# A change to a kernel

A Trainium2 kernel in raw Bass. Each change is traced through the code before it is run; then its result is given, and at the end why.

## The inputs

The reference program's inputs, by name, type and shape:

~~~text
x: float32 [8, 512, 256]
ctx_1024: float32 [8, 1024, 256]
mask_1x1xSxS2_bk1: bool [1, 1, 512, 1024]
L0_xattn_w_q: float32 [256, 1024]
L0_xattn_w_k: float32 [256, 1024]
L0_xattn_w_v: float32 [256, 1024]
L0_xattn_w_o: float32 [1024, 256]
L0_ffn_kernel: float32 [256, 256]
L0_ffn_bias: float32 [256]
L0_ffn_a: float32 [256, 16]
L0_ffn_b: float32 [16, 256]
~~~

## The kernel

This version passes the check below. Parts that the changes do not touch are left out, as marked.

~~~python
import concourse.bass as bass
from concourse import mybir
from contextlib import ExitStack
fp32 = mybir.dt.float32
fp16 = mybir.dt.float16
i32 = mybir.dt.int32
u8 = mybir.dt.uint8
ALU = mybir.AluOpType
ACT = mybir.ActivationFunctionType
AX = mybir.AxisListType
P = 128
EPS = 1e-5
QMAX = 7.0
ROUND = 1.5 * 2.0 ** 23
LOWEST = -3.0e38
MASKED = -1.0e30
WINDOW = 160
REST = WINDOW - P
GROUP = P // REST
WS = 64.0
def xattn_ffn(nc, x, ctx_in, mask, w_q, w_k, w_v, w_o, kern, bias, lora_a, lora_b, out):
    B, S, D = x.shape
    K = ctx_in.shape[1]
    HD = w_q.shape[1]
    DH = 64
    H = HD // DH
    R = lora_a.shape[1]
    ST, KT, DT, HT = S // P, K // P, D // P, HD // P
    NG = H // GROUP
    PV_BEHIND, HALF_BUFS, TURN_BUFS = 3, 3, 4
    SCALE = DH ** -0.5
    F_EXP = SCALE / (WS * WS)
    x_v = x.rearrange("b (t p) d -> b p t d", p=P)
# ... lines 34 to 40 left out
    with es:
        def sb(name, shape, dt=fp32):
            return es.enter_context(nc.sbuf_tensor(name, shape, dt))
        def sem(name):
            return es.enter_context(nc.semaphore(name))
        ident = sb("ident", [P, P])
# ... lines 47 to 49 left out
        ffn_w = sb("ffn_w", [P, DT, D])
        ffn_t = sb("ffn_t", [P, DT, D])
        ffn_scale = sb("ffn_scale", [P, 4])
        a_sb = sb("a_sb", [P, DT, R])
        aT = sb("aT", [R, D])
        b_sb = sb("b_sb", [R, D])
        bias_row = sb("bias_row", [1, D])
        bias_all = sb("bias_all", [P, D])
        mask_u8 = sb("mask_u8", [P, ST, K], u8)[:, :, :]
        flag = sb("flag", [P, 1], i32)
        span = sb("span", [P, 20])
        batch_row = sb("batch_row", [P, B, 2])
        key_rows = sb("key_rows", [P, B, 2], i32)
        wait_slot = sb("wait_slot", [P, 1])
        ARENA = 186 * 1024
        arena = sb("arena", [P, ARENA // 4])
        class Layout:
            def __init__(self):
                self.at = 0
            def take(self, shape, dt=fp32):
                n = 1
                for s in shape:
                    n *= s
                words = n if dt in (fp32, i32) else n // 2
                a = arena[:, self.at:self.at + words]
                self.at += words
                assert self.at * 4 <= ARENA, self.at * 4
                if dt != fp32:
                    a = a.bitcast(dt)
                names = [f"a{i}" for i in range(len(shape))]
                if len(shape) == 1:
                    return a
                return a.rearrange(f"p ({' '.join(names)}) -> p {' '.join(names)}",
                                   **{m: s for m, s in zip(names[1:], shape[1:])})
# ... lines 84 to 112 left out
        g_x2T = g.take([DT, P])
        g_y = g.take([2, D])
        f = Layout()
        f_q = [f.take([2, HT, S], fp16) for _ in range(2)]
        f_raw = Layout()
        raw_q = f_raw.take([DT * HD])
        f_raw.at = f.at // 2
        raw_k, raw_v = f_raw.take([DT * HD]), f_raw.take([DT * HD])
        w_hi = [f.take([DT * HD], fp16) for _ in range(4)]
        w_lo = [f.take([DT * HD], fp16) for _ in range(4)]
        f_ffn_hi = f.take([DT, D], fp16)
        f_ffn_lo = f.take([DT, D], fp16)
        c_in = [f.take([D]) for _ in range(2)]
        c_rest = f.take([D])
        x_in = f.take([ST, D])
        xn = f.take([ST, D])
        xT_hi = f.take([DT, S], fp16)
        xT_lo = f.take([DT, S], fp16)
# ... lines 131 to 137 left out
        vr = [f.take([H, DH + 1], fp16) for _ in range(2)]
        vs_hi = f.take([H, DH + 1], fp16)
        vs_lo = f.take([H, DH + 1], fp16)
# ... lines 141 to 147 stand in the diff
        counts = an.take([K], fp16)
        scratch = an.take([K], fp16)
        probs = [f.take([GROUP, WINDOW]) for _ in range(2)]
        p_half = [f.take([3, GROUP, P], fp16) for _ in range(HALF_BUFS)]
        pT = [f.take([3, GROUP, P], fp16) for _ in range(TURN_BUFS)]
        neg_max = [f.take([GROUP]) for _ in range(2)]
        inv_sum = [f.take([GROUP]) for _ in range(2)]
# ... lines 155 to 160 stand in the diff
        x1b = [f.take([D]) for _ in range(2)]
        x2 = f.take([D])
        x2T_hi = f.take([DT, P], fp16)
# ... lines 164 to 174 left out
        t_var = f.take([1])
        t_minus = f.take([1])
# ... lines 177 to 183 stand in the diff
        gp_t = ps_b[0:2]
        gp_o, gp_w = ps_b[2], ps_b[3]
        p_scores = [ps_a[:, i, :].rearrange("p (i n) -> p i n", i=2) for i in range(2)]
        p_max = [p_scores[i][:, 0, 2 * WINDOW:2 * WINDOW + GROUP] for i in range(2)]
        p_out = ps_b[0]
        p_lora, p_bias = ps_b[0], ps_a[:, 1, 512:1024]
        p_item = ps_b[1:4]
        p_max_row, p_max_all = ps_a[0:1, 0, 0:P], ps_a[:, 0, 512:513]
        ident_made = sem("ident_made")
        consts_made = sem("consts_made")
        w_loaded = sem("w_loaded")
        ffn_loaded = sem("ffn_loaded")
        mask_loaded = sem("mask_loaded")
        mask_cast = sem("mask_cast")
        counted = sem("counted")
        setup_dve = sem("setup_dve")
        ffn_max_part = sem("ffn_max_part")
# ... lines 201 to 203 left out
        ffn_max_all = sem("ffn_max_all")
        aT_made = sem("aT_made")
        aT_copied = sem("aT_copied")
# ... lines 207 to 212 stand in the diff
        g_ones = sem("g_ones")
        gx_loaded = sem("gx_loaded")
# ... lines 215 to 238 left out
        raw_loaded = [sem(f"raw_loaded{i}") for i in range(4)]
        split_hi = sem("split_hi")
        split_lo = [sem(f"split_lo{i}") for i in range(4)]
        scaled = sem("scaled")
        ffn_split = sem("ffn_split")
        ffn_steps = sem("ffn_steps")
        keep_made = sem("keep_made")
        x_loaded = sem("x_loaded")
        gathered = [sem(f"gathered{i}") for i in range(2)]
        rest_gathered = sem("rest_gathered")
# ... lines 249 to 253 left out
        xn_made = sem("xn_made")
        item_made = sem("item_made")
        item_hi = sem("item_hi")
        item_done = sem("item_done")
# ... lines 258 to 303 left out
        NS = ST * NG
        NT = B * ST
        LAST = B * NS
        SLOTS = LAST + 3 * NG
        LANES = 3
        QUADS = B // GROUP
        PROJ = [["c", "x0"], [], ["x1"], ["k0", "k1"],
                ["k2", "k3"], [], ["q0"], ["q1"],
                ["q2", "q3"], [], ["q4"], ["q5"],
                ["q6", "q7"], [], ["v0"], ["v1"]]
# ... lines 314 to 321 stand in the diff
            if k % (NS * GROUP) // NS == 2 and k < LAST - GROUP * NS and k % NS in QUAD_ITEMS:
# ... lines 323 to 346 left out
        class Start:
# ... lines 348 to 350 left out
            hi_item = item
# ... lines 352 to 382 stand in the diff
                return ALL_PROJ.index("h") + 1
            k = (quad * GROUP - 2) * NS + next(u for u in QUAD_ITEMS if QUAD_ITEMS[u] == "h")
            return items_at[k] + slot_items(k)[0].index("h") + 1
        def values_ready(batch):
            quad = batch // GROUP
            if quad == 0:
                return ALL_PROJ.index("r1") + 1
# ... lines 390 to 397 stand in the diff
                    sp.wait_ge(pv_made, k - TURN_BUFS + 1)
                sp.dma_start_transpose(
                    pT[k % TURN_BUFS].rearrange("p i h q -> p (i h) q"),
                    p_half[k % HALF_BUFS].rearrange("p i h q -> p (i h q)")).then_inc(turned[k % TURN_BUFS], 16)
            def rest_values(batch):
                sp.wait_ge(item_done, values_ready(batch))
# ... lines 404 to 408 left out
            def slot(s):
# ... lines 410 to 420 left out
                if s.g == 2 and 0 <= tile < NT:
                    if tile >= 2:
                        sp.wait_ge(t_var_made, tile - 1)
                    sp.dma_start(x_res[:, tile % 2], xt_v[tile]).then_inc(res_loaded[tile % 2], 16)
                tile = s.k // NG - 3
                if s.g == 3 and 0 <= tile:
                    sp.wait_ge(out_made, tile + 1)
                    sp.dma_start(outt_v[tile], y[:, tile % 2]).then_inc(out_stored[tile % 2], 16)
            for k in range(SLOTS):
# ... lines 430 to 446 stand in the diff
                pool.wait_ge(ln_pow_made, n - 1)
                nc.gpsimd.tensor_tensor(ln_shift, ln_minus, ln_rstd, ALU.mult).then_inc(ln_rstd_made, 1)
            def rest_parts(i):
                return p_half[i][:, 2].rearrange("p e (c k) -> p e c k", c=P // REST)
            def split_probs(k):
                pool.wait_ge(exp_made, k + 1)
                if k >= HALF_BUFS:
                    old = k - HALF_BUFS
                    pool.wait_ge(turned[old % TURN_BUFS], 16 * (old // TURN_BUFS + 1))
                main, rest = probs[k % 2][:, :, 0:P], probs[k % 2][:, :, P:WINDOW]
                hi_main, lo_main = p_half[k % HALF_BUFS][:, 0], p_half[k % HALF_BUFS][:, 1]
                rests = rest_parts(k % HALF_BUFS)
                nc.gpsimd.tensor_copy(hi_main, main).then_inc(p_hi_made, 1)
                nc.gpsimd.tensor_copy(rests[:, :, 0:2, :], rest.unsqueeze(2).broadcast_to([P, GROUP, 2, REST])) \
                    .then_inc(p_hi_made, 1)
                pool.wait_ge(p_hi_made, 2 * k + 1)
# ... lines 463 to 478 stand in the diff
                    pool.wait_ge(t_var_made, tile + 1)
                    nc.gpsimd.tensor_tensor(t_rstd, t_var, neg_half[:, 0:1], ALU.pow).then_inc(t_pow_made, 1)
                    pool.wait_ge(t_pow_made, tile + 1)
                    nc.gpsimd.tensor_tensor(t_shift, t_minus, t_rstd, ALU.mult).then_inc(t_rstd_made, 1)
                    nc.gpsimd.tensor_tensor(x1b[tile % 2], x1, bias_all[:, :], ALU.add).then_inc(x1b_made, 1)
                if s.u == 1 and s.norm_ahead:
                    pool.wait_ge(item_made, ALL_PROJ.index("c") + 1 if s.batch == 0 else items_at[s.k - 1 - NS] + 1)
                    gather(s.batch + 2)
                if s.u == 2 and s.batch % GROUP == 1 and s.batch < B - GROUP:
                    pool.wait_ge(item_made, rest_ready(s.batch))
                    gather_rest(s.batch // GROUP + 1)
                if s.u == 11 and s.norm_ahead:
# ... lines 491 to 496 stand in the diff
                kind, j = name[0], int(name[1:] or 0)
                act.wait_ge(item_made, s.item(i, 1))
                bank = p_item[s.bank(i)]
# ... lines 500 to 515 left out
                elif kind == "v":
                    n = H // 2
                    ins = nc.scalar.activation(v_hi[par][:, n * j:n * (j + 1), 0:DH],
                                               bank[:, :].rearrange("p (h d) -> p h d", h=n), ACT.Copy,
                                               scale=span[:, KEEP:KEEP + 1])
                elif kind == "r":
# ... lines 522 to 525 left out
                    ins = nc.scalar.activation(vs_hi[:, n * j:n * (j + 1), 0:DH],
                                               bank[:, :].rearrange("p (h d) -> p h d", h=n), ACT.Copy,
                                               scale=span[:, REST_KEEP:REST_KEEP + 1])
# ... lines 529 to 531 left out
            def exps(k):
                act.wait_ge(max_made, k + 1)
                if k >= 2:
                    act.wait_ge(p_lo_made, k - 1)
                for h in range(GROUP):
                    ins = nc.scalar.activation(probs[k % 2][:, h, :],
                                               p_scores[k % 2][:, h % 2, h // 2 * WINDOW:(h // 2 + 1) * WINDOW],
                                               ACT.Exp, bias=neg_max[k % 2][:, h:h + 1], scale=F_EXP)
                ins.then_inc(exp_made, 1)
            def norm_apply(t, n):
                act.wait_ge(ln_rstd_made, n)
                nc.scalar.activation(xn[:, t, :], x_in[:, t, :], ACT.Identity, bias=ln_shift[:, t:t + 1],
                                     scale=ln_rstd[:, t:t + 1]).then_inc(xn_made, 1)
            def tail_item(s, i, name):
                act.wait_ge(item_made, s.item(i, 1))
                bank = p_item[s.bank(i)]
                if name == "n":
                    ins = nc.scalar.activation(x2T_hi.rearrange("p t q -> p (t q)"), bank[:, 0:D], ACT.Copy)
                else:
                    m = slice(HT // 2 * int(name[1]), HT // 2 * (int(name[1]) + 1))
# ... lines 552 to 577 stand in the diff
                    if name in SPLIT:
# ... lines 579 to 583 left out
        def fast_dve(dve):
            links = [0]
            def link(ins):
                links[0] += 1
                ins.then_inc(f_chain, 1)
                dve.wait_ge(f_chain, links[0])
# ... lines 590 to 604 left out
            def item(s, i, name):
# ... lines 606 to 638 left out
                ins.then_inc(item_done, 1)
            def maxima(k):
                dve.wait_ge(scored, k + 1)
                link(nc.vector.tensor_reduce(
                    p_max[k % 2].rearrange("p (i e) -> p e i", e=2),
                    p_scores[k % 2][:, :, 0:2 * WINDOW].rearrange("p e (i k) -> p e i k", i=2), AX.X, ALU.max,
# ... lines 645 to 664 stand in the diff
                        nc.vector.memset(vr[par][REST * (GROUP - 1):P], 0.0)
                    nc.vector.memset(vs_lo[:, :, DH], 0.0)
                    nc.vector.tensor_scalar(vs_hi[:, :, DH], ones_h[:, 0:H], span[:, REST_KEEP:REST_KEEP + 1], None,
# ... lines 668 to 676 stand in the diff
                    split_before = sum(other in SPLIT for other, _ in s.late[:i - len(s.proj)])
                    dve.wait_ge(item_hi, s.hi_item(len(s.proj) + split_before, 1))
                else:
                    dve.wait_ge(item_made, s.item(i, 1))
# ... lines 681 to 707 left out
            def slot(s):
# ... lines 709 to 719 left out
                first = 1
# ... lines 721 to 728 stand in the diff
                    for i, (name, tile) in enumerate(b.late):
# ... lines 730 to 737 left out
        def fast_pe(pe):
            def wt(i, half):
                return (w_hi, w_lo)[half][i].rearrange("p (t n) -> p t n", t=HT if i == 3 else DT)
            def halves(dst, terms, first=True, last=True):
                n = 3 * len(terms)
                for j, (a_hi, a_lo, b_hi, b_lo) in enumerate(terms):
                    for i, (a, c) in enumerate(((a_hi, b_hi), (a_hi, b_lo), (a_lo, b_hi))):
                        at = 3 * j + i
# ... lines 746 to 751 left out
            def item(s, i, name):
# ... lines 753 to 768 left out
                elif kind == "k":
                    a, z = K_TILES * j, K_TILES * (j + 1)
                    for m in range(a, z):
                        cols = slice(m * P, (m + 1) * P)
# ... lines 773 to 775 left out
                elif kind == "q":
                    cols = slice(j * P, (j + 1) * P)
                    mm = halves(bank[:, :], [(wt(0, 0)[:, d, cols], wt(0, 1)[:, d, cols], xT_hi[:, d, :],
                                              xT_lo[:, d, :]) for d in range(DT)])
                else:
                    high, low = (cT_hi, cT_lo) if kind == "v" else (rT_hi, rT_lo)
                    cols = slice(j * 512, (j + 1) * 512)
# ... lines 783 to 791 left out
            def scores(k):
                par, t, grp = k // NS % 2, k % NS // NG, k % NG
                if t == 0:
# ... lines 795 to 800 stand in the diff
                        for e in range(2):
                            own = slice(e * DH, (e + 1) * DH)
# ... lines 803 to 806 left out
                mm.then_inc(scored, 1)
# ... lines 808 to 813 stand in the diff
                    pe.wait_ge(attn_made, k)
                turn, cols = pT[k % TURN_BUFS], DH + 1
# ... lines 816 to 819 left out
                    mm = nc.tensor.matmul(dst, turn[:, 2, e, :], vr[par][:, h, :], start=False, stop=True)
# ... lines 821 to 827 stand in the diff
                if name == "k0":
                    pe.wait_ge(item_done, ALL_PROJ.index("c") + 1)
                item(start, i, name)
# ... lines 831 to 837 stand in the diff
                bank = claim(s, i)
# ... lines 839 to 871 left out
                slot(Slot(k))
# ... lines 873 to 882 stand in the diff
            after_setup(sp)
            for w, src in ((wq, w_q), (wk, w_k), (wv, w_v), (wo, w_o)):
                sp.dma_start(w, src.rearrange("(t p) n -> p t n", p=P)).then_inc(w_loaded, 16)
            with sp.Fori(0, B) as b:
                sp.wait_ge(y_made, b * ST + 1)
                sp.dma_start(g_x[:, :, :], x_v[b]).then_inc(gx_loaded, 16)
                sp.dma_start(g_c[:, :, :], ctx_v[b]).then_inc(gc_loaded, 16)
# ... lines 890 to 942 left out
                def link(ins, apart=False):
                    chain[0] += 1
                    ins.then_inc(g_dve, 1)
                    dve.wait_ge(g_dve, base + chain[0])
                    if apart:
                        nc.vector.memset(wait_slot[:, :], 0.0)
# ... lines 949 to 1123 left out
        def _(sp):
            sp.dma_start(mask_u8[:, :, :], mask_v).then_inc(mask_loaded, 16)
            sp.dma_start(x_in, x_v[0]).then_inc(x_loaded, 16)
# ... lines 1127 to 1132 stand in the diff
            nc.gpsimd.memset(ident[:, :], 0.0).then_inc(ident_made, 1)
            pool.wait_ge(ident_made, 1)
            nc.gpsimd.affine_select(out=ident[:, :], in_=ident[:, :], compare_op=ALU.not_equal, fill=1.0, base=0,
                                    pattern=[[-1, P]], channel_multiplier=1).then_inc(ident_made, 1)
            nc.gpsimd.memset(ones_row[:, :], 1.0).then_inc(consts_made, 1)
            nc.gpsimd.memset(ones_h[:, :], 1.0).then_inc(consts_made, 1)
            nc.gpsimd.memset(neg_half[:, :], -0.5).then_inc(consts_made, 1)
            nc.gpsimd.iota(key_no, pattern=[[1, K]], base=0, channel_multiplier=0,
                           allow_small_or_imprecise_dtypes=True).then_inc(consts_made, 1)
            nc.gpsimd.iota(key_left, pattern=[[-1, K]], base=K, channel_multiplier=0,
                           allow_small_or_imprecise_dtypes=True).then_inc(consts_made, 1)
            nc.gpsimd.iota(batch_row[:, :, :], pattern=[[K, B], [0, 2]], base=0, channel_multiplier=0,
                           allow_small_or_imprecise_dtypes=True).then_inc(consts_made, 1)
            nc.gpsimd.iota(span[:, SLOT:SLOT + 1], pattern=[[0, 1]], base=0, channel_multiplier=1,
                           allow_small_or_imprecise_dtypes=True).then_inc(consts_made, 1)
# ... lines 1148 to 1154 stand in the diff
            act.dma_start(ffn_w[:, :, :], kern.rearrange("(t p) n -> p t n", p=P)).then_inc(ffn_loaded, 16)
            act.dma_start(a_sb[:, :, :], lora_a.rearrange("(t p) r -> p t r", p=P)).then_inc(ffn_loaded, 16)
            act.dma_start(b_sb[:, :], lora_b).then_inc(ffn_loaded, 16)
            act.dma_start(bias_row[:, :], bias.rearrange("(o n) -> o n", o=1)).then_inc(ffn_loaded, 16)
# ... lines 1159 to 1183 stand in the diff
            steps = [0]
            def link(ins):
                steps[0] += 1
                ins.then_inc(setup_dve, 1)
                dve.wait_ge(setup_dve, steps[0])
# ... lines 1189 to 1191 left out
            dve.wait_ge(x_loaded, 16)
            for t in range(ST):
                ins = nc.vector.bn_stats(ln_stats[:, t, :], x_in[:, t, :])
            link(ins)
            for t in range(ST):
# ... lines 1197 to 1264 stand in the diff
        @block.tensor
        def _(pe):
            pe.wait_ge(consts_made, 7)
# ... lines 1268 to 1272 left out
            mm.then_inc(counted, 1)
            pe.wait_ge(ident_made, 2)
            pe.wait_ge(ffn_loaded, 64)
# ... lines 1276 to 1281 stand in the diff
                                      start=True, stop=True)
# ... lines 1283 to 1308 stand in the diff
_OUTS = [((8, 512, 256), 'float32')]
# ... lines 1310 to 1327 left out
~~~

## The check

Each version is built for the chip and then run in the instruction-level simulator with its race detector on. The run must end, and the outputs must be finite and agree with the reference within bounds. A version can fail by a data race, a semaphore race, a deadlock, NaN or inf, wrong values, a read of memory that it has not written, or a refusal by the build. The simulator fills memory that was never written with NaN and refuses most reads of bytes that still belong to an earlier tile. The race detector takes semaphore waits and drains, with what follows from them, as order. Queue order serves between TensorE's matmuls and transposes, except in the row-tile case below; on another engine it does not order a compute instruction's write after an earlier compute instruction's read, whatever the distance. It also counts as data races, when nothing orders them, two engines on one PSUM bank and 32-partition quadrant, reads included; two matmuls from different row tiles of one tiling mode into one bank and quadrant; and two Pool instructions in which different Q7 cores both read or both write the same 16 partitions, the cores being counted from each operand's start partition. A wait on an engine's compute instruction covers its earlier compute instructions. Most reads of SBUF or PSUM bytes last written under another tensor's name are refused, padding included.

## Change 1, to the kernel above

~~~diff
--- before.py
+++ after.py
@@ -141,7 +141,6 @@
         an = Layout()
         an.at = f.at
         mask_h = an.take([ST, K], fp16)
-        masked = an.take([K], fp16)
         penalty = an.take([K], fp16)
         key_no = an.take([K], fp16)
         key_left = an.take([K], fp16)
@@ -155,6 +154,9 @@
         f_raw.at = f.at
         raw_w = [raw_q, raw_k, raw_v, f_raw.take([DT * HD])]
         attn = [f.take([HD]) for _ in range(2)]
+        lora_at = Layout()
+        lora_at.at = f.at
+        lora = lora_at.take([DT, D])
         oT_hi = f.take([HT, P], fp16)
         oT_lo = f.take([HT, P], fp16)
         x1 = f.take([D])
@@ -177,7 +179,7 @@
         t_rstd = f.take([1])
         t_shift = f.take([1])
         MIXED, FIRST, END, START, T0, T1, T2, SLOT, HEAD = 0, 1, 2, 3, 4, 5, 6, 8, 10
-        KEEP, REST_KEEP, REST_ROW = 11, 12, 13
+        KEEP, REST_KEEP, REST_ROW, LEAD = 11, 12, 13, 14
         ps_a = es.enter_context(nc.psum_tensor("ps_a", [P, 2, 1024], fp32))
         gp_s = ps_a
         ps_b = [es.enter_context(nc.psum_tensor(f"ps_b{i}", [P, 512], fp32)) for i in range(4)]
@@ -207,6 +209,8 @@
         lora_made = sem("lora_made")
         bias_made = sem("bias_made")
         bias_copied = sem("bias_copied")
+        lora_copied = sem("lora_copied")
+        rows_made = sem("rows_made")
         setup_done = sem("setup_done")
         ffn_made = sem("ffn_made")
         g_setup = sem("g_setup")
@@ -314,8 +318,8 @@
         QUAD_ITEMS = {5: "h", 7: "r0", 11: "r1"}
         LATE = [[("n", 3)], [("w", 2)], [("f", 3), ("o0", 1)], [("o1", 1)]]
         K_TILES = 2
-        EARLY = ["x0", "x1", "q0", "q1", "q2"]
-        ALL_PROJ = EARLY + ["q3", "q4", "q5", "h", "c", "q6", "k0", "k1", "q7", "k2", "k3", "v0", "v1", "r0", "r1"]
+        AHEAD = ["x0", "x1"] + [f"q{i}" for i in range(6)]
+        ALL_PROJ = AHEAD + ["h", "c", "q6", "k0", "k1", "q7", "k2", "k3", "v0", "v1", "r0", "r1"]
         SPLIT = ("o0", "o1", "n")
         def slot_items(k):
             proj = list(PROJ[k % NS]) if k < LAST - NS else []
@@ -352,31 +356,30 @@
             def bank(self, i):
                 return i % LANES
         W_ORDER = (0, 1, 2, 3)
-        SCALED_ORDER = (0, 2, 3)
         def split_low(eng, i):
-            eng.wait_ge(scaled, SCALED_ORDER.index(i) + 1)
+            eng.wait_ge(scaled, W_ORDER.index(i) + 1)
             eng.tensor_tensor(w_lo[i], raw_w[i], w_hi[i], ALU.subtract).then_inc(split_lo[i], 1)
-        ffn_link = [0]
+        def split_low_part(eng, i, part):
+            def cols(w):
+                return w.rearrange("p (t n) -> p t n", t=DT)[:, :, part * HD // 2:(part + 1) * HD // 2]
+            eng.wait_ge(scaled, W_ORDER.index(i) + 1)
+            eng.tensor_tensor(cols(w_lo[i]), cols(raw_w[i]), cols(w_hi[i]), ALU.subtract).then_inc(split_lo[i], 1)
         def ffn_grid(dve):
-            def link(ins):
-                ffn_link[0] += 1
+            def link(ins, done):
                 ins.then_inc(ffn_steps, 1)
-                dve.wait_ge(ffn_steps, ffn_link[0])
+                dve.wait_ge(ffn_steps, done)
             dve.wait_ge(ffn_max_all, 1)
-            link(nc.vector.tensor_scalar(ffn_scale[:, 2:3], ffn_scale[:, 1:2], 1.0 / QMAX, None, ALU.mult))
-            link(nc.vector.reciprocal(ffn_scale[:, 3:4], ffn_scale[:, 2:3]))
-            link(nc.vector.tensor_scalar(ffn_t[:, :, :], ffn_w[:, :, :], ffn_scale[:, 3:4], ROUND, ALU.mult, ALU.add))
+            link(nc.vector.tensor_scalar(ffn_scale[:, 2:3], ffn_scale[:, 1:2], 1.0 / QMAX, None, ALU.mult), 1)
+            link(nc.vector.reciprocal(ffn_scale[:, 3:4], ffn_scale[:, 2:3]), 2)
+            link(nc.vector.tensor_scalar(ffn_t[:, :, :], ffn_w[:, :, :], ffn_scale[:, 3:4], ROUND, ALU.mult, ALU.add), 3)
         def ffn_weights(dve):
-            def link(ins):
-                ffn_link[0] += 1
+            def link(ins, done):
                 ins.then_inc(ffn_steps, 1)
-                dve.wait_ge(ffn_steps, ffn_link[0])
-            link(nc.vector.tensor_scalar(ffn_w[:, :, :], ffn_t[:, :, :], ROUND, QMAX, ALU.subtract, ALU.min))
-            link(nc.vector.tensor_scalar(ffn_t[:, :, :], ffn_w[:, :, :], -8.0, ffn_scale[:, 2:3], ALU.max, ALU.mult))
-            dve.wait_ge(lora_made, 1)
-            link(nc.vector.tensor_tensor(ffn_w[:, :, :], ffn_t[:, :, :],
-                                         p_lora[:, :].rearrange("p (t n) -> p t n", t=DT), ALU.add))
-            dve.sem_inc(ffn_made, 1)
+                dve.wait_ge(ffn_steps, done)
+            link(nc.vector.tensor_scalar(ffn_w[:, :, :], ffn_t[:, :, :], ROUND, QMAX, ALU.subtract, ALU.min), 4)
+            link(nc.vector.tensor_scalar(ffn_t[:, :, :], ffn_w[:, :, :], -8.0, ffn_scale[:, 2:3], ALU.max, ALU.mult), 5)
+            dve.wait_ge(lora_copied, 1)
+            nc.vector.tensor_tensor(ffn_w[:, :, :], ffn_t[:, :, :], lora, ALU.add).then_inc(ffn_made, 1)
         def rest_ready(batch):
             quad = batch // GROUP
             if quad == 0:
@@ -390,8 +393,6 @@
             k = (quad * GROUP - 2) * NS + next(u for u in QUAD_ITEMS if QUAD_ITEMS[u] == "r1")
             return items_at[k] + slot_items(k)[0].index("r1") + 1
         def fast_sp(sp):
-            sp.wait_ge(xn_made, ST)
-            sp.dma_start(x_in, x_v[1]).then_inc(x_loaded, 16)
             def turn_probs(k):
                 sp.wait_ge(p_lo_made, k + 1)
                 if k >= TURN_BUFS:
@@ -430,17 +431,17 @@
                 slot(Slot(k))
             for i in range(2):
                 sp.wait_ge(out_stored[i], 16 * (NT // 2 + 1))
-        def fast_pool(pool):
-            def gather(b):
+        def gather(b):
                 nc.gpsimd.indirect_dma_start(
                     out=c_in[b % 2], out_offset=None, in_=ctx_rows,
                     in_offset=bass.IndirectOffsetOnAxis(ap=key_rows[:, b, 0:1], axis=0)) \
                     .then_inc(gathered[b % 2], 16)
-            def gather_rest(quad):
+        def gather_rest(quad):
                 nc.gpsimd.indirect_dma_start(
                     out=c_rest, out_offset=None, in_=ctx_rows,
                     in_offset=bass.IndirectOffsetOnAxis(ap=key_rows[:, quad, 1:2], axis=0)) \
                     .then_inc(rest_gathered, 16)
+        def fast_pool(pool):
             def norm(n):
                 pool.wait_ge(ln_var_made, n)
                 nc.gpsimd.tensor_tensor(ln_rstd, ln_var, neg_half[:, :], ALU.pow).then_inc(ln_pow_made, 1)
@@ -463,16 +464,15 @@
                 nc.gpsimd.tensor_tensor(lo_main, main, hi_main, ALU.subtract)
                 pool.wait_ge(p_hi_made, 2 * k + 2)
                 nc.gpsimd.tensor_tensor(rests[:, :, 2, :], rest, rests[:, :, 0, :], ALU.subtract).then_inc(p_lo_made, 1)
-            gather_rest(0)
-            gather(0)
+            split_low(nc.gpsimd, 2)
+            gather(1)
             for i in range(HALF_BUFS):
                 nc.gpsimd.memset(rest_parts(i)[:, :, 3, :], 0.0)
-            split_low(nc.gpsimd, 2)
-            gather(1)
+            split_probs(0)
             split_low(nc.gpsimd, 3)
             norm(2)
             def slot(s):
-                if s.k < LAST:
+                if 0 < s.k < LAST:
                     split_probs(s.k)
                 tile = s.k // NG - 2
                 if s.g == 2 and 0 <= tile < NT:
@@ -491,6 +491,12 @@
                     norm(s.batch + 3)
             for k in range(SLOTS):
                 slot(Slot(k))
+        def high(act, i):
+            act.wait_ge(raw_loaded[i], 16)
+            nc.scalar.activation(w_hi[i], raw_w[i], ACT.Copy, scale=WS).then_inc(split_hi, 1)
+        def rescale(act, i):
+            act.wait_ge(split_hi, W_ORDER.index(i) + 1)
+            nc.scalar.activation(raw_w[i], raw_w[i], ACT.Copy, scale=WS).then_inc(scaled, 1)
         def fast_act(act):
             def item(s, i, name):
                 par = 1 - s.par
@@ -552,26 +558,31 @@
                     ins = nc.scalar.activation(oT_hi[:, m, :].rearrange("p t q -> p (t q)"), bank[:, :], ACT.Copy)
                 ins.then_inc(item_hi, 1)
             s = Start()
+            high(act, 3)
             for i, name in enumerate(ALL_PROJ):
-                if name in EARLY:
+                if i < len(AHEAD):
                     continue
                 item(s, i, name)
+                if name == "k0":
+                    rescale(act, 3)
                 if name == "k1":
                     exps(0)
-                if name == "v0":
+                if name == "k3":
+                    exps(1)
+                if name == "r1":
                     for t in range(ST):
                         norm_apply(t, 2)
-                if name == "r1":
-                    act.wait_ge(ffn_made, 1)
-                    nc.scalar.activation(f_ffn_hi, ffn_w[:, :, :], ACT.Copy).then_inc(split_hi, 1)
             def slot(s):
                 for name, tile in s.late:
                     if name == "n":
                         act.wait_ge(t_rstd_made, tile + 1)
                         nc.scalar.activation(x2, x1, ACT.Identity, bias=t_shift[:, :], scale=t_rstd[:, :]) \
                             .then_inc(x2_made, 1)
-                if s.k < LAST - 1:
+                if 1 <= s.k < LAST - 1:
                     exps(s.k + 1)
+                if s.k == 4:
+                    act.wait_ge(ffn_made, 1)
+                    nc.scalar.activation(f_ffn_hi, ffn_w[:, :, :], ACT.Copy).then_inc(split_hi, 1)
                 for i, name in enumerate(s.proj):
                     item(s, i, name)
                 for i, (name, _) in enumerate(s.late):
@@ -645,20 +656,14 @@
                     negate=True))
                 nc.vector.tensor_scalar(neg_max[k % 2], p_max[k % 2], F_EXP, None, ALU.mult).then_inc(max_made, 1)
             for i, name in enumerate(ALL_PROJ):
-                if name in EARLY[0:DT]:
+                if i < len(AHEAD) - 2:
                     continue
-                if name == "q3":
-                    dve.wait_ge(split_hi, 2)
-                    nc.vector.scalar_tensor_tensor(out=w_lo[1], in0=raw_w[1], scalar=WS, in1=w_hi[1], op0=ALU.mult,
-                                                   op1=ALU.subtract).then_inc(split_lo[1], 1)
                 item(start, i, name)
-                if name == "q7":
+                if name == "v1":
                     for t in range(ST):
                         norm_stats(t, 32)
                     norm_var()
                 if name == "v0":
-                    ffn_grid(dve)
-                if name == "k3":
                     for par in range(2):
                         nc.vector.memset(v_lo[par][:, :, DH], 0.0)
                         nc.vector.tensor_scalar(v_hi[par][:, :, DH], ones_h[:, 0:H], span[:, KEEP:KEEP + 1], None, ALU.mult)
@@ -668,9 +673,8 @@
                                             ALU.mult).then_inc(keep_made, 1)
                 if name == "k1":
                     maxima(0)
-            ffn_weights(dve)
-            dve.wait_ge(split_hi, 5)
-            nc.vector.tensor_tensor(f_ffn_lo, ffn_w[:, :, :], f_ffn_hi, ALU.subtract).then_inc(ffn_split, 1)
+                if name == "k2":
+                    maxima(1)
             def tail_item(s, i, name, tile):
                 bank = p_item[s.bank(i)]
                 if name in SPLIT:
@@ -721,8 +725,15 @@
                 if b:
                     for i, name in enumerate(b.proj[:first]):
                         item(b, i, name)
-                if s.k < LAST - 1:
+                if 1 <= s.k < LAST - 1:
                     maxima(s.k + 1)
+                if s.k == 1:
+                    ffn_grid(dve)
+                if s.k == 3:
+                    ffn_weights(dve)
+                if s.k == 5:
+                    dve.wait_ge(split_hi, 5)
+                    nc.vector.tensor_tensor(f_ffn_lo, ffn_w[:, :, :], f_ffn_hi, ALU.subtract).then_inc(ffn_split, 1)
                 if b:
                     for i, name in enumerate(b.proj[first:]):
                         item(b, first + i, name)
@@ -795,6 +806,10 @@
                     pe.wait_ge(item_done, queries_done(k // NS, grp))
                 if k >= 2:
                     pe.wait_ge(exp_made, k - 1)
+                elif k == 1:
+                    pe.wait_ge(bias_copied, 1)
+                else:
+                    pe.wait_ge(ffn_max_all, 1)
                 for i in range(2):
                     m = 2 * grp + i
                     for q_half, k_half in ((0, 0), (0, 1), (1, 0)):
@@ -808,6 +823,8 @@
             def weighted_values(k):
                 par, grp = k // NS % 2, k % NG
                 pe.wait_ge(turned[k % TURN_BUFS], 16 * (k // TURN_BUFS + 1))
+                if k == 0:
+                    pe.wait_ge(lora_copied, 1)
                 if k % NS == 0:
                     pe.wait_ge(vr_loaded[par], 16 * 3 * (k // NS // 2 + 1))
                 if k >= 1:
@@ -821,7 +838,7 @@
                 mm.then_inc(pv_made, 1)
             start = Start()
             for i, name in enumerate(ALL_PROJ):
-                if name in EARLY:
+                if i < len(AHEAD):
                     continue
                 if name in ("k0", "v0"):
                     pe.wait_ge(split_lo[{"k0": 1, "v0": 2}[name]], 1)
@@ -831,7 +848,6 @@
                 if name == "k1":
                     scores(0)
                 if name == "k2":
-                    pe.wait_ge(bias_copied, 1)
                     scores(1)
             pe.wait_ge(keep_made, 1)
             def tail_item(s, i, name, tile):
@@ -873,10 +889,15 @@
         def after_setup(eng):
             for i in range(4):
                 eng.wait_ge(raw_loaded[i], 16)
-            eng.wait_ge(split_hi, 4)
-            eng.wait_ge(scaled, len(SCALED_ORDER))
-            eng.wait_ge(split_lo[0], 1)
-            eng.wait_ge(item_hi, len(EARLY))
+            eng.wait_ge(x_loaded, 32)
+            eng.wait_ge(scaled, 3)
+            eng.wait_ge(split_lo[0], 2)
+            eng.wait_ge(split_lo[1], 1)
+            eng.wait_ge(gathered[0], 16)
+            eng.wait_ge(rest_gathered, 16)
+            eng.wait_ge(item_hi, len(AHEAD))
+            eng.wait_ge(lora_copied, 1)
+            eng.wait_ge(bias_copied, 1)
             eng.wait_ge(ffn_made, 1)
             eng.wait_ge(xn_made, ST)
         def general_sp(sp):
@@ -1127,6 +1148,8 @@
             for i in W_ORDER:
                 sp.dma_start(raw_w[i].rearrange("p (t n) -> p t n", t=HT if i == 3 else DT),
                              (w_q, w_k, w_v, w_o)[i].rearrange("(t p) n -> p t n", p=P)).then_inc(raw_loaded[i], 16)
+            sp.wait_ge(xn_made, ST)
+            sp.dma_start(x_in, x_v[1]).then_inc(x_loaded, 16)
             path(sp, fast_sp, general_sp)
         @block.gpsimd
         def _(pool):
@@ -1148,7 +1171,13 @@
             pool.wait_ge(consts_made, 7)
             pool.wait_ge(ln_var_made, 1)
             nc.gpsimd.tensor_tensor(ln_rstd, ln_var, neg_half[:, :], ALU.pow).then_inc(ln_rstd_made, 1)
-            split_low(nc.gpsimd, 0)
+            split_low_part(nc.gpsimd, 0, 0)
+            split_low_part(nc.gpsimd, 0, 1)
+            pool.wait_ge(rows_made, 1)
+            gather(0)
+            pool.wait_ge(rows_made, 2)
+            gather_rest(0)
+            split_low(nc.gpsimd, 1)
             path(pool, fast_pool, general_pool)
         @block.scalar
         def _(act):
@@ -1159,25 +1188,31 @@
             act.wait_ge(mask_loaded, 16)
             for t in range(ST - 1, ST):
                 nc.scalar.activation(mask_h[:, t, :], mask_u8[:, t, :], ACT.Copy).then_inc(mask_cast, 1)
-            def high(i):
-                act.wait_ge(raw_loaded[i], 16)
-                nc.scalar.activation(w_hi[i], raw_w[i], ACT.Copy, scale=WS).then_inc(split_hi, 1)
-            def rescale(i):
-                act.wait_ge(split_hi, W_ORDER.index(i) + 1)
-                nc.scalar.activation(raw_w[i], raw_w[i], ACT.Copy, scale=WS).then_inc(scaled, 1)
-            high(0)
-            rescale(0)
+            def query_high(j):
+                i = ALL_PROJ.index(f"q{j}")
+                act.wait_ge(item_made, i + 1)
+                nc.scalar.activation(f_q[0][:, 0, j, :], p_item[i % LANES][:, :], ACT.Copy).then_inc(item_hi, 1)
+            high(act, 0)
+            act.wait_ge(aT_made, 1)
+            nc.scalar.activation(aT[:, :], p_bias[0:R, 0:D], ACT.Copy).then_inc(aT_copied, 1)
+            rescale(act, 0)
             for j in range(DT):
                 act.wait_ge(item_made, j + 1)
                 nc.scalar.activation(xT_hi[:, j, :], p_item[j][:, :], ACT.Copy).then_inc(item_hi, 1)
-            high(1)
-            high(2)
-            rescale(2)
-            for j in range(len(EARLY) - DT):
-                act.wait_ge(item_made, DT + j + 1)
-                nc.scalar.activation(f_q[0][:, 0, j, :], p_item[(DT + j) % LANES][:, :], ACT.Copy).then_inc(item_hi, 1)
-            high(3)
-            rescale(3)
+            high(act, 1)
+            rescale(act, 1)
+            query_high(0)
+            act.wait_ge(bias_made, 1)
+            nc.scalar.activation(bias_all[:, :], p_bias[:, 0:D], ACT.Copy).then_inc(bias_copied, 1)
+            query_high(1)
+            query_high(2)
+            high(act, 2)
+            query_high(3)
+            rescale(act, 2)
+            act.wait_ge(lora_made, 1)
+            nc.scalar.activation(lora.rearrange("p t n -> p (t n)"), p_lora[:, :], ACT.Copy).then_inc(lora_copied, 1)
+            query_high(4)
+            query_high(5)
             path(act, fast_act, general_act)
         @block.vector
         def _(dve):
@@ -1197,68 +1232,71 @@
                 ins = nc.vector.bn_aggr(ln_mv[:, t, :], ln_stats[:, t, :])
             link(ins)
             nc.vector.tensor_scalar(ln_var, ln_mv[:, :, 1], EPS, None, ALU.add).then_inc(ln_var_made, 1)
+            def col(i):
+                return span[:, i:i + 1]
+            dve.wait_ge(ffn_loaded, 64)
+            nc.vector.tensor_reduce(ffn_scale[:, 0:1], ffn_w[:, :, :].rearrange("p t n -> p (t n)"), AX.X, ALU.max,
+                                    apply_absolute_value=True).then_inc(ffn_max_part, 1)
+            dve.wait_ge(consts_made, 7)
+            link(nc.vector.tensor_scalar(col(T0), col(SLOT), 1.0 / REST, -0.5 * (REST - 1) / REST, ALU.mult,
+                                         ALU.add))
+            link(nc.vector.tensor_scalar(col(HEAD), col(T0), ROUND, ROUND, ALU.add, ALU.subtract))
+            link(nc.vector.tensor_scalar(col(T0), col(HEAD), -float(REST), col(SLOT), ALU.mult, ALU.add))
+            nc.vector.tensor_scalar(col(SLOT + 1), col(T0), float(P), None, ALU.add)
             dve.wait_ge(ln_rstd_made, 1)
             for t in range(ST):
                 nc.vector.tensor_scalar(xn[:, t, :], x_in[:, t, :], ln_mv[:, t, 0:1], ln_rstd[:, t:t + 1],
                                         ALU.subtract, ALU.mult).then_inc(xn_made, 1)
-            def col(i):
-                return span[:, i:i + 1]
-            dve.wait_ge(consts_made, 7)
-            dve.wait_ge(counted, 1)
-            link(nc.vector.tensor_copy(masked, ps_a[:, 0, :]))
-            nc.vector.tensor_scalar(counts, masked, S - 0.5, None, ALU.is_lt)
-            link(nc.vector.tensor_scalar(penalty, masked, -8.0, None, ALU.mult))
-            dve.wait_ge(ffn_loaded, 64)
-            nc.vector.tensor_reduce(ffn_scale[:, 0:1], ffn_w[:, :, :].rearrange("p t n -> p (t n)"), AX.X, ALU.max,
-                                    apply_absolute_value=True).then_inc(ffn_max_part, 1)
-            dve.wait_ge(aT_made, 1)
-            nc.vector.tensor_copy(aT[:, :], p_bias[0:R, 0:D]).then_inc(aT_copied, 1)
-            link(nc.vector.scalar_tensor_tensor(out=scratch, in0=masked, scalar=0.5, in1=counts, op0=ALU.is_gt,
-                                                op1=ALU.mult, accum_out=col(MIXED)))
-            for j in range(DT):
+            def input_low(j):
                 dve.wait_ge(item_hi, j + 1)
                 nc.vector.tensor_tensor(xT_lo[:, j, :], p_item[j][:, :], xT_hi[:, j, :], ALU.subtract) \
                     .then_inc(item_done, 1)
+            def query_low(j):
+                i = ALL_PROJ.index(f"q{j}")
+                dve.wait_ge(item_hi, i + 1)
+                nc.vector.tensor_tensor(f_q[0][:, 1, j, :], p_item[i % LANES][:, :], f_q[0][:, 0, j, :],
+                                        ALU.subtract).then_inc(item_done, 1)
+            def row_numbers(j):
+                link(nc.vector.tensor_scalar(scratch, key_no, col(SLOT + j), None, ALU.is_equal))
+                link(nc.vector.tensor_tensor_reduce(out=scratch, in0=scratch, in1=counts, scale=1.0, scalar=0.0,
+                                                    op0=ALU.mult, op1=ALU.add, accum_out=col(KEEP + j)))
+                link(nc.vector.tensor_scalar(col(T0), col(SLOT + j), col(FIRST), col(KEEP + j), ALU.subtract,
+                                             ALU.mult))
+                link(nc.vector.tensor_tensor(col(T1), col(T0), col(FIRST), ALU.add))
+            dve.wait_ge(counted, 1)
+            link(nc.vector.tensor_scalar(penalty, ps_a[:, 0, :], -8.0, None, ALU.mult))
             link(nc.vector.tensor_tensor_reduce(out=scratch, in0=penalty, in1=key_left, scale=1.0, scalar=LOWEST,
                                                 op0=ALU.add, op1=ALU.max, accum_out=col(FIRST)))
+            link(nc.vector.tensor_scalar(col(FIRST), col(FIRST), -1.0, float(K), ALU.mult, ALU.add))
+            link(nc.vector.tensor_copy(col(LEAD), col(FIRST)))
+            link(nc.vector.tensor_scalar(col(FIRST), col(FIRST), float(K - 1), 0.0, ALU.min, ALU.max))
+            link(nc.vector.tensor_scalar(col(START), col(FIRST), float(K - WINDOW), None, ALU.min))
+            link(nc.vector.tensor_scalar(span[:, SLOT:SLOT + 2], span[:, SLOT:SLOT + 2], col(START), None, ALU.add))
+            link(nc.vector.tensor_scalar(counts, penalty, -8.0 * (S - 0.5), None, ALU.is_gt))
+            for j in range(DT):
+                input_low(j)
+            row_numbers(0)
+            nc.vector.tensor_scalar(key_rows[:, :, 0], batch_row[:, :, 0], col(T1), None, ALU.add).then_inc(rows_made, 1)
+            query_low(0)
+            row_numbers(1)
+            link(nc.vector.tensor_scalar(col(REST_ROW), col(HEAD), float(K), col(T1), ALU.mult, ALU.add))
+            nc.vector.tensor_scalar(key_rows[:, 0:QUADS, 1], batch_row[:, 0:B:GROUP, 1], col(REST_ROW), None,
+                                    ALU.add).then_inc(rows_made, 1)
+            query_low(1)
+            query_low(2)
             link(nc.vector.tensor_tensor_reduce(out=scratch, in0=penalty, in1=key_no, scale=1.0, scalar=LOWEST,
                                                 op0=ALU.add, op1=ALU.max, accum_out=col(END)))
-            link(nc.vector.tensor_scalar(col(FIRST), col(FIRST), -1.0, float(K), ALU.mult, ALU.add))
-            link(nc.vector.tensor_scalar(col(T0), col(END), col(FIRST), float(WINDOW) - 0.5, ALU.subtract, ALU.is_lt))
-            link(nc.vector.tensor_scalar(col(T1), col(FIRST), float(K) - 0.5, col(T0), ALU.is_lt, ALU.mult))
+            query_low(3)
+            link(nc.vector.tensor_scalar(penalty, penalty, -4.0, None, ALU.is_lt))
+            link(nc.vector.tensor_tensor_reduce(out=scratch, in0=penalty, in1=counts, scale=1.0, scalar=0.0,
+                                                op0=ALU.mult, op1=ALU.add, accum_out=col(MIXED)))
+            link(nc.vector.tensor_scalar(col(T0), col(END), col(LEAD), float(WINDOW) - 0.5, ALU.subtract, ALU.is_lt))
+            link(nc.vector.tensor_scalar(col(T1), col(LEAD), float(K) - 0.5, col(T0), ALU.is_lt, ALU.mult))
             link(nc.vector.tensor_scalar(col(T2), col(MIXED), 0.5, col(T1), ALU.is_lt, ALU.mult))
             link(nc.vector.tensor_copy(flag[:, :], col(T2)))
-            nc.vector.tensor_scalar(col(FIRST), col(FIRST), float(K - 1), 0.0, ALU.min, ALU.max)
-            link(nc.vector.tensor_scalar(col(T0), col(SLOT), 1.0 / REST, -0.5 * (REST - 1) / REST, ALU.mult,
-                                         ALU.add))
-            link(nc.vector.tensor_scalar(col(HEAD), col(T0), ROUND, ROUND, ALU.add, ALU.subtract))
-            link(nc.vector.scalar_tensor_tensor(out=col(T0), in0=col(HEAD), scalar=-float(REST), in1=col(SLOT),
-                                                op0=ALU.mult, op1=ALU.add))
-            link(nc.vector.tensor_scalar(col(SLOT + 1), col(T0), float(P), None, ALU.add))
-            link(nc.vector.tensor_scalar(col(START), col(FIRST), float(K - WINDOW), None, ALU.min))
-            link(nc.vector.tensor_scalar(span[:, SLOT:SLOT + 2], span[:, SLOT:SLOT + 2], col(START), None, ALU.add))
-            for j in range(2):
-                link(nc.vector.scalar_tensor_tensor(out=scratch, in0=key_no, scalar=col(SLOT + j), in1=counts,
-                                                    op0=ALU.is_equal, op1=ALU.mult, accum_out=col(T2)))
-                if j == 0:
-                    link(nc.vector.tensor_copy(col(KEEP), col(T2)))
-                else:
-                    link(nc.vector.tensor_copy(col(REST_KEEP), col(T2)))
-                link(nc.vector.tensor_scalar(col(T0), col(SLOT + j), col(FIRST), col(T2), ALU.subtract,
-                                             ALU.mult))
-                link(nc.vector.tensor_tensor(col(T1), col(T0), col(FIRST), ALU.add))
-                if j == 0:
-                    link(nc.vector.tensor_scalar(key_rows[:, :, j], batch_row[:, :, j], col(T1), None, ALU.add))
-                else:
-                    link(nc.vector.scalar_tensor_tensor(out=col(REST_ROW), in0=col(HEAD), scalar=float(K),
-                                                        in1=col(T1), op0=ALU.mult, op1=ALU.add))
-                    link(nc.vector.tensor_scalar(key_rows[:, 0:QUADS, j], batch_row[:, 0:B:GROUP, j], col(REST_ROW),
-                                                 None, ALU.add))
             dve.sem_inc(setup_done, 1)
             dve.wait_ge(ffn_max_turned, 1)
             nc.vector.tensor_reduce(ffn_scale[0:1, 1:2], p_max_row, AX.X, ALU.max).then_inc(ffn_max_row, 1)
-            dve.wait_ge(bias_made, 1)
-            nc.vector.tensor_copy(bias_all[:, :], p_bias[:, 0:D]).then_inc(bias_copied, 1)
             dve.wait_ge(ffn_max_spread, 1)
             nc.vector.tensor_copy(ffn_scale[:, 1:2], p_max_all).then_inc(ffn_max_all, 1)
             path(dve, fast_dve, general_dve)
@@ -1276,6 +1314,11 @@
             for d in range(DT):
                 mm = nc.tensor.transpose(p_bias[0:R, d * P:(d + 1) * P], a_sb[:, d, :], ident[:, :])
             mm.then_inc(aT_made, 1)
+            pe.wait_ge(xn_made, ST)
+            for j in range(DT):
+                for t in range(ST):
+                    mm = nc.tensor.transpose(p_item[j][:, t * P:(t + 1) * P], xn[:, t, j * P:(j + 1) * P], ident[:, :])
+                mm.then_inc(item_made, 1)
             pe.wait_ge(aT_copied, 1)
             for d in range(DT):
                 mm = nc.tensor.matmul(p_lora[:, d * D:(d + 1) * D], aT[:, d * P:(d + 1) * P], b_sb[:, :],
@@ -1283,26 +1326,29 @@
             mm.then_inc(lora_made, 1)
             nc.tensor.matmul(p_bias[:, 0:D], ones_row[:, :], bias_row[:, :], start=True, stop=True) \
                 .then_inc(bias_made, 1)
+            w_q_hi, w_q_lo = (w[0].rearrange("p (t n) -> p t n", t=DT) for w in (w_hi, w_lo))
+            def query(j):
+                i = ALL_PROJ.index(f"q{j}")
+                if i >= LANES:
+                    pe.wait_ge(item_done, max(i + 1 - LANES, DT))
+                pe.wait_ge(split_lo[0], 1 + j // (HT // 2))
+                cols = slice(j * P, (j + 1) * P)
+                for d in range(DT):
+                    for n, (w, x_half) in enumerate(((w_q_hi, xT_hi), (w_q_hi, xT_lo), (w_q_lo, xT_hi))):
+                        mm = nc.tensor.matmul(p_item[i % LANES][:, :], w[:, d, cols], x_half[:, d, :],
+                                              start=(d == 0 and n == 0), stop=(d == DT - 1 and n == 2))
+                mm.then_inc(item_made, 1)
+            pe.wait_ge(item_done, DT)
+            query(0)
             pe.wait_ge(ffn_max_part, 1)
             nc.tensor.transpose(p_max_row, ffn_scale[:, 0:1], ident[:, :]).then_inc(ffn_max_turned, 1)
-            w_q_hi, w_q_lo = (w[0].rearrange("p (t n) -> p t n", t=DT) for w in (w_hi, w_lo))
-            pe.wait_ge(xn_made, ST)
-            for j in range(DT):
-                for t in range(ST):
-                    mm = nc.tensor.transpose(p_item[j][:, t * P:(t + 1) * P], xn[:, t, j * P:(j + 1) * P], ident[:, :])
-                mm.then_inc(item_made, 1)
-            pe.wait_ge(split_lo[0], 1)
-            pe.wait_ge(item_done, DT)
-            for j in range(len(EARLY) - DT):
-                cols = slice(j * P, (j + 1) * P)
-                for d in range(DT):
-                    for i, (w, x_half) in enumerate(((w_q_hi, xT_hi), (w_q_hi, xT_lo), (w_q_lo, xT_hi))):
-                        mm = nc.tensor.matmul(p_item[(DT + j) % LANES][:, :], w[:, d, cols], x_half[:, d, :],
-                                              start=(d == 0 and i == 0), stop=(d == DT - 1 and i == 2))
-                mm.then_inc(item_made, 1)
+            for j in range(1, 4):
+                query(j)
             pe.wait_ge(ffn_max_row, 1)
             nc.tensor.matmul(p_max_all, ones_row[:, :], ffn_scale[0:1, 1:2], start=True, stop=True) \
                 .then_inc(ffn_max_spread, 1)
+            for j in range(4, 6):
+                query(j)
             path(pe, fast_pe, general_pe)
 _INS = ['x', 'ctx_1024', 'mask_1x1xSxS2_bk1', 'L0_xattn_w_q', 'L0_xattn_w_k', 'L0_xattn_w_v', 'L0_xattn_w_o',
         'L0_ffn_kernel', 'L0_ffn_bias', 'L0_ffn_a', 'L0_ffn_b']
~~~

### Trace

1. The hunks in order.
 - `masked` goes, so `penalty` to `scratch` move down. `lora` takes the arena words at `oT_hi`. `LEAD` is column 14 of `span`.
 - Semaphores `lora_copied` and `rows_made` are added. `EARLY` becomes `AHEAD` (x0, x1, q0 to q5).
 - `split_low_part` splits weight 0 by column halves, each adding 1 to `split_lo[0]`. `ffn_grid` and `ffn_weights` get fixed step counts, and `ffn_weights` reads `lora` from SBUF.
 - The load of `x_v[1]`, `gather(0)` and `gather_rest(0)` move ahead of `path`. `split_probs(0)` moves earlier.
 - ACT takes `high`/`rescale` for weights 0 to 3, the `aT`, bias and LoRA copies, and six query items. `exps(1)`/`maxima(1)` move before the slots, and the FFN work into slots 1, 3, 4 and 5.
 - `scores` and `weighted_values` gain waits; `after_setup` is rewritten; the DVE and PE setup streams are reordered.

2. Sizes. `_OUTS` gives B=8, S=512, D=256, so DT=2 and ST=4. `PROJ` lists q0 to q7, so HT=8 and HD=1024; H=16, NG=4, NS=16. K=1024 if `ps_a[:, 0, :]` holds one count per key.

3. `lora` placement. `raw_w[3]` takes 2·1024 = 2048 words from the point where `attn` starts; `attn` is also 2·1024 words. `lora` starts just after both, with 512 words, which are exactly `oT_hi` (8·128 fp16). `oT_hi` is first written by a tail item, for k at least 8. `ffn_weights` reads `lora` in DVE slot 3. The `o` items follow later attention work, so no clash appears in the printed lines.

4. The moved `an` arrays. `penalty` to `scratch` occupy 2048 to 4608 words past `f.at`, over `p_half[1]`, `p_half[2]`, `pT[0]` and part of `pT[1]`. The Pool memsets of `p_half` come in `fast_pool`, after `path`. The body of `path` is left out; `dve.sem_inc(setup_done, 1)` is the signal that it would use. Values hold up: a full count gives penalty −4096, the next −4088, both exact in fp16, on opposite sides of −4092.

5. DVE column chain. `col(SLOT + 1)` is written without a link, but later links on DVE cover it before `span[:, SLOT:SLOT + 2]` is updated. `key_rows[:, :, 0]` reads `T1` unlinked; `row_numbers(1)` rewrites `T1` after three linked steps, whose waits cover that read. `LEAD` is copied before the clamp and read in the window test. `gather(0)` waits `rows_made` 1 and reads column 0; the second write goes to column 1.

6. PSUM. `p_max_row` in `ps_a` bank 0 is written after `pe.wait_ge(item_done, DT)`, and DVE's `input_low` follows its read of `ps_a[:, 0, :]`. `p_bias` is rewritten after `aT_copied`. `scores(0)` waits `ffn_max_all`, `scores(1)` `bias_copied`, and `weighted_values(0)` `lora_copied` before `ps_b[0]`. These close.

7. Can the new PE order block? `query(0)` needs `item_done` 2; `query(3)`, index 5, needs max(3, 2) = 3, which is `query_low(0)`. `ffn_max_row` follows `query_low(3)`, needing `item_hi` 6, which ACT gives after `query_high(3)`. Queries 4 and 5 need `item_done` 4 and 5. No cycle. After `path`, `split_probs(0)` waits for `exps(0)`, which needs k0 and k1 and only `split_lo[1]`; `rescale(act, 3)` precedes it. No cycle there either.

8. The halved split: does any early query item overwrite raw weights still being read? `f = Layout()` puts `f_q[0]` at word 0; `f.take([2, HT, S], fp16)` is 2·8·512/2 = 4096 words. `f_raw = Layout()` also starts at 0, so `raw_q` is words 0 to 2047. The high half of `f_q[0]`, item j, is words 256j to 256j+255: all eight lie on `raw_q`.

9. Who reads `raw_q` last? Pool, in `split_low_part(nc.gpsimd, 0, 0)` and then part 1, through `cols(raw_w[i])` as "p (t n)". Part 0 reads words 0 to 511 and 1024 to 1535. Part 1 reads words 512 to 1023 and 1536 to 2047. The removed code ran one `split_low(nc.gpsimd, 0)`, and PE waited `split_lo[0]` 1 for the whole of it before any query.

10. Now `query(j)` has `pe.wait_ge(split_lo[0], 1 + j // (HT // 2))`. For j=0 to 3 that is 1, for j=4 and 5 it is 2.
 - j=0: ACT writes words 0 to 255, already read by part 0.
 - j=1: words 256 to 511, the same.
 - j=2: words 512 to 767, which part 1 reads.
 - j=3: words 768 to 1023, which part 1 reads.
 - j=4, j=5: words 1024 to 1535, behind count 2.
 The wait follows the weight columns the matmul reads (256 to 383 for j=2), not the bytes that ACT's write covers.

11. Could another wait order `query_high(2)` after part 1? ACT waits `item_made` 5. PE's `query(2)` has index 4 and waits `item_done` max(2, 2) = 2 and `split_lo[0]` 1. `item_done` 2 comes from DVE's `input_low`; DVE's last wait on Pool is `ln_rstd_made` 1, before part 0. `bias_made`, `split_hi` and `aT_made` come from PE and ACT. `rows_made` goes from DVE to Pool, the wrong direction. For j=3, `item_done` 3 is `query_low(0)`, which again has no Pool wait. The Trainium skill's big-picture page says that the engines run in parallel and synchronise only through semaphores, so part 1's read and ACT's writes are unordered.

12. Remaining places, briefly. The early load of `x_v[1]` waits `xn_made` ST, which covers the reads of `x_in`. `f_ffn_hi` waits `ffn_made`, and `f_ffn_lo` waits `split_hi` 5, which is counts 0 to 3 plus this one. These hold.

13. Weighing. The certain fault is the missing order between Pool's read of `raw_q` words 512 to 1023 and ACT's `query_high(2)` and `query_high(3)` writes to them. It is met during setup, before the branch. A detector that takes only waits and drains, with what follows from them, as order off TensorE should report it whatever the timing. Wrong low weights would be a later consequence. The forecast is a data race in SBUF.

Verdict before the run: it fails with a data race (chance of passing: 5 in 100).

### Result

The version failed with a data race.

~~~text
RaceCondition: Single-core race (core 0)
WRITE(arena) without proper synchronization with prior op READ(arena) which is Pool instruction #17, but this WRITE is only synchronized with Pool instructions through #16.
Prior Instruction I-724 :  PL TensorTensor wait:S[scaled]>=1 out=[dt.float16@arena_set+25088:[[95232, 128], [1024, 2], [1, 512]]] in=[dt.float32@arena_set+512:[[47616, 128], [1024, 2], [1, 512]], dt.float16@arena_set+16896:[[95232, 128], [1024, 2], [1, 512]]] op=AluOpType.subtract  update:S[split_lo0]++1
Current Instruction I-2088 : ACT Activation wait:S[item_made]>=5 out=[dt.float16@arena_set+1024:[[95232, 128], [1, 512]]] in=[dt.float32@ps_b2_set:[[512, 128], [1, 512]], 0, 1, 0] func=ActivationFunctionType.Copy  update:S[item_hi]++1
~~~

## Trying a fix

Steps 10 and 11 found it. I-724 is Pool's part 1: its read at arena+512 in rows of 1024 includes words 512 to 1023. I-2088, with `item_made` 5, is `query_high(2)`, covered only through Pool #16. ACT must wait for `split_lo[0]` 2, which then also serves `query_high(3)`.

~~~diff
--- before.py
+++ after.py
@@ -1206,4 +1206,5 @@
             nc.scalar.activation(bias_all[:, :], p_bias[:, 0:D], ACT.Copy).then_inc(bias_copied, 1)
             query_high(1)
+            act.wait_ge(split_lo[0], 2)
             query_high(2)
             high(act, 2)
~~~

Count 2 on `split_lo[0]` comes from part 1, so its reads precede both ACT writes, while queries 0 and 1 keep the early start. Part 1 needs only `scaled` 1, already given by ACT, so no cycle arises. The main risk is a hidden second fault: `split_probs(0)` now precedes `split_low(nc.gpsimd, 3)`, whose source shares bytes with `attn`; left-out slot lines likely order those. Otherwise the counts agree. Chance of passing: 79 in 100.

The patched version passed the check.

The run confirms that the wait closes the reported race and that no second fault shows in the simulator; the patched version was not run on a chip. The patch cures the fault. It gives up the overlap of part 1 with `query_high(2)` and the ACT steps behind it; PE can still start queries 2 and 3 at count 1. "ACT must wait" is too strong: count 2 in PE's `query(2)` would also do. The forecast's order for `attn` was a guess at left-out lines.

## Why change 1 failed

The rule, from the race check: a write needs a wait or a drain, directly or through what follows from it, that orders it after an earlier read of the same bytes on another engine. Before the change, one `split_low` read the whole of weight 0, and PE awaited its single increment before any early query, so each ACT write of a query's high half followed the complete read through `item_made`.

On a chip, as the big-picture page says that engines synchronise only through semaphores, a late Pool could subtract from overwritten weights; how often is not run.

The trace in hindsight. Steps 8 to 11 decided it, and they hold: the overlay of `raw_q` on the high half, then the split halves against the wait count, then the search for another order.

Step 3's "for k at least 8" rests on left-out lines and is probably wrong: if the numbers in `LATE` are distances in tiles, as in the printed `s.k // NG - 2`, then `("o0", 1)` in its third entry puts the first `oT_hi` write at k = 6. That is still after `ffn_weights` in slot 3, and `act.wait_ge(ffn_made, 1)` in ACT's slot 4 orders ACT's write after DVE's read of `lora`. Step 7's claim of no cycle after `path` rests on left-out lines too, since most of PE's item code is unprinted. Step 4 leans on the unprinted body of `path` too. The patched version's pass supports the conclusions of these steps in the simulator, no clash and no cycle, because the patch leaves that code alone; it does not support the figure 8. The predicted clash at `query_high(3)` follows from the code but is not named by the message; the same wait covers it, since ACT writes query 3 later in its queue.

To carry over. When one producer step is split so that consumers may start after the first part, check every buffer laid over the producer's inputs: the wait must cover the bytes that later writes overlay, not only the columns that the consumer reads.
